# A change to a kernel

A Trainium2 kernel in raw Bass. Each change is traced through the code before it is run; then its result is given, and at the end why.

## The inputs

From the reference program:

~~~python
kernel_name = 'mk_seq_preln_d1_jaxref_r8_a2981b'
_drawn_inputs = setup_inputs
def setup_inputs(seed: int=0):
    np.random.seed(seed)
    _w = jnp.asarray
    def _L0_attn_setup():
        import jax, jax.numpy as jnp
        import numpy as np
        D_K, D_MODEL, NUM_HEADS = (64, 128, 16)
        def _xavier(key, shape):
            fan_in, fan_out = (shape[-2], shape[-1])
            limit = float(np.sqrt(6.0 / (fan_in + fan_out)))
            return jax.random.uniform(key, shape, jnp.float32, -limit, limit)
        key = jax.random.key(seed)
        kx, kq, kk, kv, ko = jax.random.split(key, 5)
        x = jax.random.normal(kx, (2, 256, D_MODEL), dtype=jnp.float32)
        w_q = _xavier(kq, (NUM_HEADS, D_MODEL, D_K))
        w_k = _xavier(kk, (NUM_HEADS, D_MODEL, D_K))
        w_v = _xavier(kv, (NUM_HEADS, D_MODEL, D_K))
        w_o = _xavier(ko, (NUM_HEADS * D_K, D_MODEL))
        return {'x': x, 'w_q': w_q, 'w_k': w_k, 'w_v': w_v, 'w_o': w_o}
    _L0_attn_in = _L0_attn_setup()
    def _L0_ffn_setup():
        import math
        import jax, jax.numpy as jnp
        import numpy as np
        B, S, D, F, E = (8, 256, 128, 512, 8)
        CAPACITY_FACTOR = 1.0
        key = jax.random.key(seed)
        k1, k2, k3, k4 = jax.random.split(key, 4)
        x = jax.random.normal(k1, (B, S, D), dtype=jnp.float32)
        Wr = jax.random.normal(k2, (D, E), dtype=jnp.float32) * (1.0 / math.sqrt(D))
        W1 = jax.random.normal(k3, (E, D, F), dtype=jnp.float32) * (1.0 / math.sqrt(D))
        W2 = jax.random.normal(k4, (E, F, D), dtype=jnp.float32) * (1.0 / math.sqrt(F))
        return {'x': x, 'Wr': Wr, 'W1': W1, 'W2': W2}
    _L0_ffn_in = _L0_ffn_setup()
    _d = {'L0_attn_x': _L0_attn_in['x'], 'L0_attn_w_q': _L0_attn_in['w_q'], 'L0_attn_w_k': _L0_attn_in['w_k'], 'L0_attn_w_v': _L0_attn_in['w_v'], 'L0_attn_w_o': _L0_attn_in['w_o'], 'L0_ffn_Wr': _L0_ffn_in['Wr'], 'L0_ffn_W1': _L0_ffn_in['W1'], 'L0_ffn_W2': _L0_ffn_in['W2']}
    _x0 = _d['L0_attn_x']
    _d['L0_attn_x'] = jax.random.normal(jax.random.fold_in(jax.random.key(seed), 1), (4, 1024, 128), dtype=_x0.dtype)
    del _x0
    return _d
def setup_inputs(seed=0):
    import zlib
    import numpy as np
    out = dict(_drawn_inputs(seed))
    spreads = {}
    factors = {}
    for name, (base, spread) in spreads.items():
        noise = np.random.default_rng([zlib.crc32(name.encode()), seed]).standard_normal(out[name].shape)
        drawn = base * np.exp(spread * noise) if base else spread * noise
        out[name] = jnp.asarray(drawn.astype(out[name].dtype))
    for name, factor in factors.items():
        out[name] = (out[name] * factor).astype(out[name].dtype)
    return out
~~~

## The kernel

This version passes the check below. Parts that the changes do not touch are left out, as marked.

~~~python
from contextlib import ExitStack
import concourse.bass as bass
from concourse import mybir
F32 = mybir.dt.float32
F32R = mybir.dt.float32r
I32 = mybir.dt.int32
U32 = mybir.dt.uint32
BF16 = mybir.dt.bfloat16
ALU = mybir.AluOpType
ACT = mybir.ActivationFunctionType
AX_X = mybir.AxisListType.X
P = 128
HALF = 512
EPS = 1e-5
OCTS = 4
def block_kernel(nc, x_in, w_q, w_k, w_v, w_o, w_r, w_1, w_2, out):
    B, S, D = x_in.shape
    H, _, DK = w_q.shape
    E, _, F = w_1.shape
    T = B * S
    TT = T // P
    QT = S // P
    KT = S // P
    HT = HALF // P
    PAIRS = B * H // 2
    HALVES = 2 * PAIRS
    HP = H // 2
    CAP = -(-T // E)
    FC = F // P
    ST = CAP // P
# ... lines 31 to 33 left out
    assert D == P and 2 * DK == P and 2 * HALF == S and CAP == HALF and PAIRS % 2 == 0 and KT == 8
# ... lines 35 to 40 left out
    W = D + 2
    slots_d = nc.dram_tensor("tokens_by_slot", (E * CAP, W), F32, kind="Internal").ap()
    out_rows = out.rearrange("b s d -> (b s) d")
    with ExitStack() as ctx:
        def sb(name, shape, dt=F32):
            return ctx.enter_context(nc.sbuf_tensor(name, shape, dt))
        def sem(name):
            return ctx.enter_context(nc.semaphore(name))
        x2 = sb("x2", [P, TT * W])[:, :].rearrange("p (t w) -> p t w", w=W)
        ring = sb("ring", [P, KT * S])
        ident = sb("ident", [P, P])
# ... lines 52 to 56 left out
        h_rows = sb("h_rows", [P, QT, D])
# ... lines 58 to 68 left out
        with ExitStack() as later:
            def sb_later(name, shape, dt=F32):
                return later.enter_context(nc.sbuf_tensor(name, shape, dt))
            w1_sb = sb_later("w1", [P, E * F])
            w2_sb = sb_later("w2", [P, FC * E * D])
            w1_high, w1_low = (sb_later(n, [P, E * F], F32R) for n in ("w1_high", "w1_low"))
            xeT_high, xeT_low = ([sb_later(f"{n}{i}", [P, HALF], F32R) for i in range(2)]
                                 for n in ("xeT_high", "xeT_low"))
            rT = [sb_later(f"rT{i}", [P, FC * HALF]) for i in range(2)]
            ye = [sb_later(f"ye{i}", [P, HALF]) for i in range(2)]
        keysA = [[sb(f"keysA{i}{p}", [P, S], F32R) for p in range(2)] for i in range(2)]
        queriesA = [[sb(f"queriesA{i}{p}", [P, S], F32R) for p in range(2)] for i in range(2)]
        keysB = [[sb(f"keysB{i}{p}", [KC, S], F32R) for p in range(2)] for i in range(2)]
        queriesB = [[sb(f"queriesB{i}{p}", [KC, S], F32R) for p in range(2)] for i in range(2)]
        hT = sb("hT", [P, 2 * S])
        h2T = hT[:, 0:S]
        wst = [sb(f"wst{i}", [P, 6 * DK]) for i in range(2)]
        wo = [sb(f"wo{i}", [P, D]) for i in range(3)]
        h_high, h_low = (sb(n, [P, S], F32R) for n in ("h_high", "h_low"))
        w_high, w_low = ([sb(f"{n}{i}", [P, 4 * DK], F32R) for i in range(2)] for n in ("w_high", "w_low"))
        qk_high, qk_rest = ([sb(f"{n}{i}", [P, HALF], F32R) for i in range(2)] for n in ("qk_high", "qk_rest"))
        V = sb("V", [P, 5 * KT * P])
        wv = sb("wv", [P, 4 * P])
        wv_high, wv_low = (sb(n, [P, 4 * P], F32R) for n in ("wv_high", "wv_low"))
        acc = [sb(f"acc{i}", [P, S]) for i in range(2)]
# ... lines 94 to 99 stand in the diff
        XE = min(E, KT * S // (ST * W))
        def xe(e):
            at = (e % XE) * ST * W
            return ring[:, at:at + ST * W].rearrange("p (n w) -> p n w", w=W)
        def P_tile(kt, p):
            at = (2 * kt + p) * HALF
            return ring[:, at:at + HALF]
        def P_both(kt):
            return ring[:, kt * S:(kt + 1) * S]
        ps_w = ctx.enter_context(nc.psum_tensor("ps_w", [P, 2 * S], F32))
        ps_m = [ctx.enter_context(nc.psum_tensor(f"ps_m{i}", [P, S], F32)) for i in range(2)]
        ps_s = [ps_w[:, i * HALF:(i + 1) * HALF] for i in range(3)]
        ps_z = ps_w[:, 3 * HALF:4 * HALF]
        lent_qk, lent_turn = ps_m[1][:, 0:HALF], ps_m[1][:, HALF:S]
        lent_out, lent_max = ps_m[0][:, 0:HALF], ps_m[0][:, HALF:S]
        x_first = sem("x_first")
        keys_filled = sem("keys_filled")
        first_cast = sem("first_cast")
        first_cast_by_dve = sem("first_cast_by_dve")
        first_copied = sem("first_copied")
        first_key_low = sem("first_key_low")
        first_low = sem("first_low")
        first_placed = [sem(f"first_placed{g}") for g in range(2)]
        x_loaded = [sem(f"x_loaded{b}") for b in range(B)]
# ... lines 124 to 133 left out
        residual_ready = sem("residual_ready")
        h_turned = sem("h_turned")
# ... lines 136 to 140 left out
        qk_done = sem("qk_done")
        qk_cast = sem("qk_cast")
        key_direct = sem("key_direct")
        qk_low = sem("qk_low")
        high_placed = [sem(f"high_placed{i}") for i in range(2)]
        low_placed = [sem(f"low_placed{i}") for i in range(2)]
        wv_loaded = sem("wv_loaded")
        wv_high_split = sem("wv_high_split")
        wv_low_split = sem("wv_low_split")
        v_done = sem("v_done")
        v_copied = sem("v_copied")
        m_done = [sem(f"m_done{p}") for p in range(2)]
        maxed = sem("maxed")
        c_turned = sem("c_turned")
        c_copied = sem("c_copied")
        c_placed = sem("c_placed")
        scores_ready = sem("scores_ready")
        exp_done = sem("exp_done")
        pv_done = sem("pv_done")
        summed = sem("summed")
        sums_done = sem("sums_done")
        sums_copied = sem("sums_copied")
        z_copied = sem("z_copied")
        recip_done = sem("recip_done")
        spread = [sem(f"spread{h}") for h in range(2)]
# ... lines 166 to 171 stand in the diff
        end_added = sem("end_added")
        end_turned = sem("end_turned")
        end_copied = sem("end_copied")
        blank_ready = sem("blank_ready")
        row_numbers = sem("row_numbers")
        slots_cleared = sem("slots_cleared")
        w1_loaded = sem("w1_loaded")
        w2_loaded = sem("w2_loaded")
        centre_ready = sem("centre_ready")
        wr_made = sem("wr_made")
        wr_ready = sem("wr_ready")
        w1_centred = sem("w1_centred")
        h2_turned = sem("h2_turned")
        h2T_ready = sem("h2T_ready")
        logits_done = sem("logits_done")
        shifted = sem("shifted")
        route_exp = sem("route_exp")
        onehot_ready = sem("onehot_ready")
        totals_ready = sem("totals_ready")
        ranks_done = sem("ranks_done")
        ranks_read = sem("ranks_read")
        index_ready = sem("index_ready")
        scattered = [sem(f"scattered{b}") for b in range(B)]
        residual_stored = sem("residual_stored")
        xe_loaded = [sem(f"xe_loaded{i}") for i in range(XE)]
# ... lines 197 to 206 left out
        def h_tok(b):
            return h_rows[:, :, :]
        def hT_of(b, g):
            at = (b % 2) * S + g * HALF
            return hT[:, at:at + HALF]
        def x_tiles(b, t0=0, nt=QT):
            return x2[:, b * QT + t0:b * QT + t0 + nt, 0:D]
        def x_tile(b, t):
            return x2[:, b * QT + t, 0:D]
        def turn_bank(b, g):
            return ps_s[g] if b == 0 else lent_turn
        def sums_bank(j, h):
            return lent_qk if (j, h) == (LAST, 0) else ps_s[2]
        end_heads = [[[lent_max, lent_turn]] * 2, [[lent_max, lent_turn], ps_s[0:2]]]
# ... lines 221 to 227 left out
        def qk_bank(j, use):
            return {(1, 0): ps_s[2], (1, 2): lent_turn}.get((j, use), lent_qk)
# ... lines 230 to 236 left out
        LAST = PAIRS - 1
# ... lines 238 to 245 left out
        def out_no(j, h):
            return 2 * j + h + 1 if j < LAST - 2 else 2 * (LAST - 2) + 2 * h + j - (LAST - 2) + 1
        def in_order(engine, pair):
            for j in range(PAIRS):
                pair(j, j % 2, j // HP)
        SPLIT_IN = {0: 0}
        SPLIT_IN.update((HP * b - 2, b) for b in range(1, B))
        def early(j, ahead):
            b, odd = divmod(j + ahead + 3, GROUP)
            return b if odd == 0 and 1 <= b < B else None
        GROUP = 4
        GROUPS = PAIRS // GROUP
        IN_LAST = {0: [(0, lent_max), (1, lent_out)], 1: [(2, lent_turn)], 2: [(3, lent_max), (4, lent_out)],
                   3: [(5, lent_turn)]}
        IN_FIRST = {0: [(6, lent_max), (7, lent_out)]}
        def single_values(j):
            return j < GROUP
        def value_tiles(j, oct):
            g, i = divmod(j, GROUP)
            if i == GROUP - 1 and g + 1 < GROUPS:
                return [(g + 1, t, bank) for t, bank in IN_LAST[oct]]
            return [(g, t, bank) for t, bank in IN_FIRST.get(oct, [])] if i == 0 and g > 0 else []
        def values_no(g, t):
            return KT * g + t + 1
        def place_of(j):
            g, i = divmod(j, GROUP)
            return 0 if g % 2 == 1 and i == GROUP - 1 else 1 + i
        def V_of(j, kt, p):
            at = (place_of(j) * KT + kt) * P + p * DK
            return V[:, at:at + DK]
        def loads_of(j):
            k = j // 2
# ... lines 278 to 283 stand in the diff
        ROUTED = [(b, 0, QT) for b in range(B - 1)] + [(B - 1, g * HT, HT) for g in range(2)]
        def part_of(u):
            b, t0, nt = ROUTED[u]
            return slice(b * QT + t0, b * QT + t0 + nt)
        def hot_of(u):
            t = part_of(u)
            return hot_b[:, t.start * E:t.stop * E]
        def steps_of(u, bank):
            nt = ROUTED[u][2]
            return [bank[:, k * QT * E:(k * QT + nt) * E].rearrange("p (t e) -> p t e", e=E) for k in range(3)]
        def known(j, *which):
            return j in which
        @block.sync
        def _(sp):
            for g in range(2):
                sp.dma_start(x_tiles(0, g * HT, HT),
                             x_t[0][:, g * HT:(g + 1) * HT, :]).then_inc(x_loaded[0] if g else x_first, 16)
            def load_tokens(b):
                sp.dma_start(x_tiles(b), x_t[b]).then_inc(x_loaded[b], 16)
            def load_weights(j, par):
                hp = j % HP
                view = wst[par][:, 0:4 * DK].rearrange("p (h t k) -> p h t k", h=2, t=2)
                if j == 0:
                    view = wst[par][:, 0:4 * DK].rearrange("p (t h k) -> p h t k", h=2, t=2)
                sp.dma_start(view[:, :, 0, :], wq_d[:, 2 * hp:2 * hp + 2, :]).then_inc(w_loaded[par], 16)
# ... lines 309 to 320 left out
            def load_wo(j):
                sp.dma_start(wo[j % 3][:, :].rearrange("p (o d) -> p o d", o=1),
                             wo_d[:, j % HP:j % HP + 1, :]).then_inc(wo_loaded[j % 3], 16)
# ... lines 324 to 356 left out
            def place(j, par, use):
                half, p = divmod(use, 2)
# ... lines 359 to 390 left out
            def pair(j, par, b):
# ... lines 392 to 416 left out
                if j >= 3:
                    sp.wait_ge(wo_done, out_no(j - 3, 1))
# ... lines 419 to 421 left out
                if j > HP and j % HP == 2:
                    store_residual(j // HP - 1)
            def store_residual(b):
                if b < B - 1:
                    sp.wait_ge(wo_added, 2 * HP * (b + 1))
                else:
                    sp.wait_ge(end_added, QT)
                sp.dma_start(out_t[b], x_tiles(b)).then_inc(residual_stored, 16)
            place_first()
            in_order(sp, pair)
# ... lines 432 to 434 left out
            for c in range(FC):
                sp.dma_start(w2_sb[:, c * E * D:(c + 1) * E * D].rearrange("p (e d) -> p e d", e=E),
# ... lines 437 to 448 left out
        def _(pool):
            pool.wait_ge(dve_consts, 2)
            pool.affine_select(out=ident[:, :], in_=ident[:, :], compare_op=ALU.is_equal, fill=0.0,
# ... lines 452 to 467 left out
            def inverse_root(n):
                v, y, t = (roots[:, n, k, :] for k in range(3))
                pool.wait_ge(moments_ready, 2 * n + 2)
                then(pool.tensor_scalar(v, moments[:, n, :, 1], EPS, None, ALU.add))
                then(pool.tensor_scalar(y.bitcast(I32), v.bitcast(I32), -0.5, float(0x5F3759DF), ALU.mult, ALU.add))
                for step in range(3):
                    then(pool.tensor_tensor(t, y, y, ALU.mult))
                    then(pool.tensor_tensor(t, t, v, ALU.mult))
                    then(pool.tensor_scalar(t, t, -0.5, 1.5, ALU.mult, ALU.add))
# ... lines 477 to 480 left out
                pool.tensor_scalar(t, t, -1.0, 0.0, ALU.mult, ALU.add).then_inc(root_ready, 1)
            def residual(b):
                pool.wait_ge(h_ready, 2 * b + 2)
                pool.tensor_tensor(x_tiles(b), x_tiles(b), h_tok(b), ALU.add).then_inc(residual_ready, 1)
# ... lines 485 to 525 left out
            def add_up(j, h, kt):
# ... lines 527 to 534 left out
                pool.tensor_tensor(acc[h][:, :], before, P_both(kt), ALU.add).then_inc(summed, 1)
            def pair(j, par, b):
                for h in range(2):
                    for kt in range(1, KT - LAST_BY_PE if known(j, LAST) and h == 1 else KT):
# ... lines 539 to 542 left out
                        if early(j, 0) is not None and (h, kt) == (0, 1):
                            inverse_root(early(j, 0))
                        if early(j, -1) is not None and (h, kt) == (0, 1):
                            residual(early(j, -1))
                        if routed(j, "b") is not None and (h, kt) == (0, 1):
                            inverse_root(B + routed(j, "b"))
                        if known(j, HP) and (h, kt) == (0, 1):
                            number_rows()
                        if routed(j, "d") is not None and h == 1 and kt % 2 == 1:
# ... lines 552 to 554 left out
                        if routed(j, "e") is not None and (h, kt) == (0, 1):
                            scatter(routed(j, "e"), range(4, QT))
                        add_up(j, h, kt)
            in_order(pool, pair)
# ... lines 559 to 561 left out
            for e in range(E):
                for n in range(ST):
                    pool.wait_ge(ye_ready, e * ST + n + 1)
                    pool.indirect_dma_start(
                        out=out_rows, in_=ye[e % 2][:, n * D:(n + 1) * D], in_offset=None,
# ... lines 567 to 569 left out
        def _(act):
            def copy_hT(b, g):
                n = 2 * b + g
                act.wait_ge(h_turned, n + 1)
# ... lines 574 to 579 left out
            def copy_h2T(b, g):
# ... lines 581 to 583 left out
                act.activation(h2T[:, g * HALF:(g + 1) * HALF], lent_turn, ACT.Copy).then_inc(h2T_ready, 1)
# ... lines 585 to 594 left out
            def first_norm(b, g):
                act.wait_ge(residual_ready, b)
                act.wait_ge(h_turned, 2 * b)
                normalise(b, b, g, lambda t: h_tok(b)[:, t, :], h_ready)
            def end_copy(h, k):
                at = (2 * h + k) * 2 * P
                act.wait_ge(end_turned, 2 * h + k + 1)
                act.activation(h2T[:, at:at + 2 * P], end_turns[k][:, 0:2 * P], ACT.Copy).then_inc(end_copied, 1)
            def copy_wr():
                act.wait_ge(wr_made, 1)
                act.activation(wr_c[:, :], lent_turn[:, 0:E], ACT.Copy).then_inc(wr_ready, 1)
# ... lines 606 to 630 left out
            def split_high_tokens(b, g):
                act.wait_ge(hT_ready, 2 * b + g + 1)
                if b > 0:
                    act.wait_ge(qk_done, 4 * HP * b - 2 + 2 * g)
# ... lines 635 to 637 left out
            def copy_v(j, par, half, bank):
                act.wait_ge(v_done, 2 * j + half + 1)
                at = place_of(j) * KT * P + half * HALF
                act.activation(V[:, at:at + HALF], bank, ACT.Copy).then_inc(v_copied, 1)
# ... lines 642 to 646 left out
            def copy_v_tile(g, t, bank):
                act.wait_ge(pv_done, OCTS * (GROUP * g - 1))
                act.wait_ge(v_done, values_no(g, t))
                at = 1 - g % 2
                act.activation(V[:, :].rearrange("p (s k c) -> p s k c", s=5, k=KT)[:, at:at + GROUP, t, :],
# ... lines 652 to 655 left out
            def copy_z(j, h):
                act.wait_ge(pv_done, 2 * (2 * j + h) + 2)
                if j >= 2:
                    act.wait_ge(wo_done, out_no(j - 2, h))
# ... lines 660 to 678 left out
            def pair(j, par, b):
                nxt = 1 - par
                last = known(j, LAST)
                for oct in range(OCTS):
# ... lines 683 to 710 left out
                    if early(j, 0) is not None and oct >= 2:
                        copy_hT(early(j, 0), oct - 2)
                    if routed(j, "c") is not None and oct < 2:
# ... lines 714 to 724 left out
                    if early(j, 0) is not None and oct < 2:
# ... lines 726 to 728 left out
                    if routed(j, "c") is not None and oct == 3:
# ... lines 730 to 744 left out
            in_order(act, pair)
# ... lines 746 to 762 left out
            ps_t = [lent_qk, lent_turn]
# ... lines 764 to 774 left out
        def _(dve):
            dve.memset(ident[:, :], 1.0).then_inc(dve_consts, 1)
# ... lines 777 to 784 left out
            def third_order(v, y, t):
                then(dve.tensor_tensor(t, y, y, ALU.mult))
                then(dve.tensor_tensor(t, t, v, ALU.mult))
                then(dve.scalar_tensor_tensor(out=t, in0=t, scalar=-10.0 / 3.0, in1=t, op0=ALU.add, op1=ALU.mult))
                then(dve.scalar_tensor_tensor(out=y, in0=t, scalar=5.0, in1=y, op0=ALU.add, op1=ALU.mult))
            def second_order(v, y, t):
# ... lines 791 to 793 left out
                return dve.scalar_tensor_tensor(out=y, in0=t, scalar=1.5 * left, in1=y, op0=ALU.add, op1=ALU.mult)
# ... lines 795 to 806 left out
            def inverse_root(n, c):
                v, y, t = (roots[:, n, k, c] for k in range(3))
                dve.wait_ge(moments_ready, 2 * n + -(-c.stop // HT))
                then(dve.tensor_scalar(v, moments[:, n, c, 1], EPS, None, ALU.add))
                then(dve.tensor_scalar(y.bitcast(I32), v.bitcast(I32), -0.5, float(0x5F3759DF), ALU.mult, ALU.add))
# ... lines 812 to 828 left out
            def second_moments(b, g):
                dve.wait_ge(wo_added, 2 * HP * (b + 1))
                find_moments(B + b, b, g)
            def choose(u, bank):
# ... lines 833 to 840 left out
                then(dve.scalar_tensor_tensor(out=marked, in0=same, scalar=-float(E), in1=iota_e[:, 0:nt, :],
                                              op0=ALU.mult, op1=ALU.add))
# ... lines 843 to 845 left out
            def add_totals(u):
                dve.wait_ge(onehot_ready, u + 1)
                with nc.allow_low_precision(reason="counts of at most eight tiles are exact"):
                    dve.tensor_reduce(totals[:, u, :], hot_of(u).rearrange("p (t e) -> p e t", e=E), AX_X,
                                      ALU.add).then_inc(totals_ready, 1)
            def find_slots(u, bank):
# ... lines 852 to 857 left out
                then(dve.tensor_reduce(rank, kept, AX_X, ALU.add))
                dve.tensor_scalar(past, rank, float(CAP), float(E * CAP), ALU.is_ge, ALU.mult)
                then(dve.scalar_tensor_tensor(out=slot, in0=first_e, scalar=float(CAP), in1=rank,
                                              op0=ALU.mult, op1=ALU.add))
                dve.scalar_tensor_tensor(out=scatter_at[:, t], in0=past, scalar=float(E * CAP), in1=slot,
                                         op0=ALU.add, op1=ALU.add).then_inc(ranks_read, 1)
            def find_shares(u):
# ... lines 865 to 867 left out
                then(dve.tensor_reduce(total, ex[:, part_of(u), :], AX_X, ALU.add))
                then(dve.reciprocal(total, total))
                dve.wait_ge(ranks_read, u + 1)
                dve.tensor_tensor(x2[:, part_of(u), D], total, roots[:, B + b, 1, t0:t0 + nt],
                                  ALU.mult).then_inc(index_ready, 1)
            def low_qk(j, use):
                s = use % 2
                if not (j == 1 and use < 2):
                    dve.wait_ge(low_placed[s], 32 * (2 * (j - 1) + use // 2))
                dve.wait_ge(qk_cast, 4 * (j - 1) + use + 1)
                dve.tensor_tensor(qk_rest[s][:, :], qk_bank(j, use), qk_high[s][:, :].bitcast(F32),
                                  ALU.subtract).then_inc(qk_low, 1)
            def cast_first(done, bank, to, c):
                dve.wait_ge(qk_done, done)
                dve.tensor_copy(to[0][1][DK:P, c], bank[DK:P, :]).then_inc(first_cast_by_dve, 1)
            def reduce_max(v, h, qt, p):
                dve.wait_ge(m_done[p], v + 1)
                dve.tensor_reduce(mxw[h][:, p * HT + qt:p * HT + qt + 1], ps_m[p][:, :], AX_X, ALU.max).then_inc(maxed, 1)
            def recip(j, h, quarter):
                c = slice(quarter * P, (quarter + 1) * P)
                dve.wait_ge(sums_copied, sums_no(j, h))
                dve.reciprocal(sums[:, c], sums[:, c]).then_inc(recip_done, 1)
            def scale_z(j, h):
                if joint(j):
                    dve.wait_ge(spread[h], 64 * (j + 1))
                else:
                    dve.wait_ge(recip_done, 4 * sums_no(j, h))
                dve.wait_ge(z_copied, 2 * j + h + 1)
                by = by_sums[h] if joint(j) else sums
                dve.tensor_tensor(z[j % 2][h][:, :], by[:, :], z[j % 2][h][:, :], ALU.mult).then_inc(z_ready, 1)
# ... lines 898 to 905 stand in the diff
                turned = end_sums[h].rearrange("p (t k c) -> p t k c", t=HT, k=2)[:, :, :, 0]
                dve.reciprocal(end_scale[:, h, :, :], turned).then_inc(end_inverse, 1)
                dve.wait_ge(end_inverse, h + 1)
                for k in range(2):
                    tiles = range(h * HT + 2 * k, h * HT + 2 * k + 2)
                    dve.wait_ge(end_out, HT if h == 0 else tiles[-1] + 1)
                    for t in tiles:
                        c = slice((t - h * HT) * P, (t - h * HT + 1) * P)
                        ins = dve.scalar_tensor_tensor(out=x_tile(b, t), in0=end_heads[h][k][0][:, c],
                                                       scalar=end_scale[:, h, t - h * HT, 0:1], in1=x_tile(b, t),
                                                       op0=ALU.mult, op1=ALU.add)
                    then(ins)
                    for t in tiles:
                        c = slice((t - h * HT) * P, (t - h * HT + 1) * P)
                        dve.scalar_tensor_tensor(out=x_tile(b, t), in0=end_heads[h][k][1][:, c],
                                                 scalar=end_scale[:, h, t - h * HT, 1:2], in1=x_tile(b, t),
                                                 op0=ALU.mult, op1=ALU.add).then_inc(end_added, 1)
                for t in range(h * HT, (h + 1) * HT):
                    dve.wait_ge(end_added, t + 1)
                    ins = dve.bn_stats(moment_parts[:, t, :], x_tile(b, t))
                then(ins)
                for t in range(h * HT, (h + 1) * HT):
                    ins = dve.bn_aggr(moments[:, n, t, :], moment_parts[:, t, :])
                then(ins)
            def end_root(h):
                n, c = 2 * B - 1, slice(h * HT, (h + 1) * HT)
                v, y, t = (roots[:, n, k, c] for k in range(3))
                then(dve.tensor_scalar(v, moments[:, n, c, 1], EPS, None, ALU.add))
                then(dve.tensor_scalar(y.bitcast(I32), v.bitcast(I32), -0.5, float(0x5F3759DF), ALU.mult, ALU.add))
# ... lines 935 to 942 left out
                dve.wait_ge(root_ready, B + b if b < B - 1 else B + u)
                e = ex[:, t, :]
                dve.tensor_tensor(e, e, wide(roots[:, B + b, 1, t0:t0 + nt], nt), ALU.mult).then_inc(shifted, 1)
            def pair(j, par, b):
                nxt = 1 - par
                first, last = known(j, 0), known(j, LAST)
                for oct in range(OCTS):
                    v = 8 * j + 6 + 2 * oct
                    h, qt = (1, 2) if oct == 0 else (0, 2 * oct - 2) if oct < 3 else (1, 0)
                    if not (last and oct >= 2):
                        vh, vqt = ((1, 1), (1, 3), (0, 1), (0, 3))[oct]
                        reduce_max(v - 1, vh, vqt, 1)
                        reduce_max(v - 1, vh, vqt, 0)
                    if oct == 2 and last:
                        scale_z(j - 1, 1)
                    if oct == 1 and not first:
                        recip(j - 1, 1, 0)
                    if oct == 3 and known(j, LAST - 1):
                        recip(j, 0, 0)
                    if last and oct == 3:
                        end_half(0)
                    if first and oct == 0:
                        low_qk(1, 1)
                    if oct < 2 and not last:
# ... lines 967 to 972 stand in the diff
                        recip(j - 1, 1, 1)
                    if oct == 3 and known(j, LAST - 1):
                        recip(j, 0, 1)
                    if routed(j, "c") is not None and oct == 2:
                        choose(routed(j, "c"), lent_turn)
                        shift(routed(j, "c"))
                    if routed(j, "d") is not None and oct == 0:
                        find_slots(routed(j, "d"), lent_turn)
                        find_shares(routed(j, "d"))
                    both = routed(j, "c") is not None or known(j, LAST - 1)
                    if j >= 2 and not last:
                        if oct == 0 or oct == 2 and not both:
                            scale_z(j - 2, oct // 2)
                        if oct == 0 and both:
                            scale_z(j - 2, 1)
                    if last and oct == 0:
                        scale_z(j - 2, 1)
                        scale_z(j - 1, 0)
                    if oct == 2 and not (first or last or both):
                        recip(j - 1, 1, 3)
                    if not (last and oct >= 1):
                        if oct in (1, 3) and not (first and oct == 1):
                            dve.wait_ge(c_turned, 2 * j + (1 if oct == 1 else 2))
                        reduce_max(v, h, qt, 1)
# ... lines 997 to 1006 left out
                    if early(j, 1) is not None and oct in (0, 2):
                        first_moments(early(j, 1), oct // 2)
                    if routed(j, "a") is not None and oct in (0, 2):
                        second_moments(routed(j, "a"), oct // 2)
                    if routed(j, "c") is not None and oct == 2:
                        add_totals(routed(j, "c"))
                    if known(j, 2) and oct == 1:
                        dve.tensor_scalar(centre[:, :], ident[:, :], -1.0 / D, None, ALU.add).then_inc(centre_ready, 1)
# ... lines 1015 to 1023 left out
            in_order(dve, pair)
# ... lines 1025 to 1038 left out
            ps_t = [lent_qk, lent_turn]
            def finish(e, tiles):
                if e >= 2:
                    dve.wait_ge(stored[e % 2], 16 * ST * (e // 2))
                for n in tiles:
                    dve.wait_ge(down_done, e * ST + n + 1)
                    dve.scalar_tensor_tensor(out=ye[e % 2][:, n * D:(n + 1) * D], in0=down_bank(n),
                                             scalar=xe(e)[:, n, D:D + 1], in1=xe(e)[:, n, 0:D],
                                             op0=ALU.mult, op1=ALU.add).then_inc(ye_ready, 1)
# ... lines 1048 to 1069 left out
        def _(pe):
            pe.wait_ge(consts, 3)
            pe.wait_ge(dve_consts, 4)
            def spin(times, bank=ps_z):
                for _ in range(times):
                    pe.matmul(bank[:, 0:P], ident[:, :], ident[:, :], start=True, stop=True)
            def turn_h(b, g):
                pe.wait_ge(h_ready, 2 * b + g + 1)
                for i in range(HT):
                    mm = pe.transpose(turn_bank(b, g)[:, i * P:(i + 1) * P], h_tok(b)[:, HT * g + i, :], ident[:, :])
                mm.then_inc(h_turned, 1)
            def project_qk(j, par, use, b):
                half, p = divmod(use, 2)
                w, c = slice(p * P, (p + 1) * P), slice(half * HALF, (half + 1) * HALF)
                bank = qk_bank(j, use)
                if known(j, 1):
                    pe.wait_ge(w_loaded[par], 48)
                    mm = pe.matmul(bank, wst[par][:, w], hT[:, c], start=True, stop=True)
                else:
# ... lines 1089 to 1092 left out
                    mm = pe.matmul(bank, w_high[par][:, w], h_high[:, c], start=False, stop=True)
                mm.then_inc(qk_done, 1)
            def project_v(j, par, half, b, bank):
                pe.wait_ge(w_loaded[par], loads_of(j))
                for i in range(HT):
                    t = b * S + half * HALF + i * P
                    mm = pe.matmul(bank[:, i * P:(i + 1) * P], hT[:, t:t + P],
                                   wst[par][:, 4 * DK:6 * DK], start=True, stop=True)
                mm.then_inc(v_done, 1)
            def project_tile(g, t, bank):
                b, c = GROUP * g // HP, slice(t * P, (t + 1) * P)
# ... lines 1104 to 1111 left out
            def max_scores(v, par, h, qt):
                at = h * HALF + qt * P
                pe.wait_ge(maxed, 2 * v)
                for kh in range(2):
                    for p in (1, 0):
                        r = slice(p * DK, (p + 1) * DK)
                        mm = pe.matmul(ps_m[p][:, kh * HALF:(kh + 1) * HALF], queriesA[par][p][r, at:at + P],
                                       keysA[par][p][r, kh * HALF:(kh + 1) * HALF], start=True, stop=True)
                        if kh == 1:
                            mm.then_inc(m_done[p], 1)
            def first_visit(v, p):
                at, r = v * P, slice(p * DK, (p + 1) * DK)
                if v > 0:
                    pe.wait_ge(maxed, 2 * v - p)
                for kh in range(2):
                    mm = pe.matmul(ps_m[p][:, kh * HALF:(kh + 1) * HALF], queriesA[0][p][r, at:at + P],
                                   keysA[0][p][r, kh * HALF:(kh + 1) * HALF], start=True, stop=True)
                mm.then_inc(m_done[p], 1)
# ... lines 1130 to 1144 left out
            def turn_max(j, h, bank):
                pe.wait_ge(maxed, 8 * (2 * j + h) + 8)
                pe.transpose(bank[0:2 * HT, 0:P], mxw[h][:, :], ident[:, :]).then_inc(c_turned, 1)
# ... lines 1148 to 1165 left out
            def values(j, par, oct):
# ... lines 1167 to 1173 left out
                for i in range(4):
                    kt = 4 * (oct % 2) + i
                    pe.wait_ge(exp_done, 2 * UNITS * j + 8 * oct + 2 * i + 2)
                    for p in range(2):
                        mm = pe.matmul(ps_z[p * DK:(p + 1) * DK, :],
                                       V_of(j, kt, p), P_tile(kt, p),
                                       start=(kt == 0), stop=(kt == KT - 1))
                mm.then_inc(pv_done, 1)
            def sums_by_pe(j, h, tiles):
                for kt in tiles:
                    for p in range(2):
                        pe.matmul(sums_bank(j, h)[p * DK:(p + 1) * DK, :], ones[:, :], P_tile(kt, p),
                                  start=(kt == KT - LAST_BY_PE), stop=False)
            def softmax_sums(j, h, by_pe=0):
                bank = sums_bank(j, h)
                pe.wait_ge(summed, 7 * (2 * j + h) + 7 - by_pe)
                if joint(j):
                    for p in range(2):
                        for half in range(2):
                            at = p * DK + half * DK // 2
                            mm = pe.matmul(bank[at:at + DK // 2, :], ones[:, 0:DK // 2],
                                           acc[half][:, p * HALF:(p + 1) * HALF], start=True, stop=True)
                    mm.then_inc(sums_done, 1)
                    return
                for p in range(2):
                    mm = pe.matmul(bank[p * DK:(p + 1) * DK, :], ones[:, :], acc[h][:, p * HALF:(p + 1) * HALF],
                                   start=(by_pe == 0), stop=True)
                mm.then_inc(sums_done, 1)
            def project_out(j, h, bank):
                pe.wait_ge(wo_loaded[j % 3], 16 * (j // 3) + 16)
# ... lines 1204 to 1213 stand in the diff
                for i in range(HT):
                    mm = pe.transpose(lent_turn[:, i * P:(i + 1) * P], x_tile(b, HT * g + i), ident[:, :])
                mm.then_inc(h2_turned, 1)
            def make_logits(u, bank, tiles):
                b, t0, nt = ROUTED[u]
                pe.wait_ge(wr_ready, 1)
                if b < B - 1:
                    pe.wait_ge(h2T_ready, 2 * b + 2)
                else:
                    if u == B:
                        pe.wait_ge(ranks_read, B)
                    pe.wait_ge(end_copied, (t0 + tiles[-1]) // 2 + 1)
                for t in tiles:
                    mm = pe.matmul(bank[:, t * E:(t + 1) * E], h2T[:, (t0 + t) * P:(t0 + t + 1) * P], wr_c[:, :],
                                   start=True, stop=True)
                if tiles[-1] == nt - 1:
                    mm.then_inc(logits_done, 1)
            def end_turn_sums(h):
                pe.wait_ge(sums_copied, sums_no(LAST, h))
                if h == 1:
                    pe.wait_ge(z_copied, HALVES)
                for i in range(HT):
                    mm = pe.transpose(end_sums[h][:, i * P:(i + 1) * P], sums[:, i * P:(i + 1) * P], ident[:, :])
                mm.then_inc(sums_turned, 1)
            def end_project(h, tiles):
                pe.wait_ge(wo_loaded[LAST % 3], 16 * (LAST // 3) + 16)
                pe.wait_ge(z_copied, 2 * LAST + h + 1)
                for i in tiles:
                    for p in range(2):
                        r = slice(p * DK, (p + 1) * DK)
                        mm = pe.matmul(end_heads[h][i // 2][p][:, i * P:(i + 1) * P], z[LAST % 2][h][r, i * P:(i + 1) * P], wo[LAST % 3][r, :],
                                       start=True, stop=True)
                    mm.then_inc(end_out, 1)
            def end_turn(h, k):
# ... lines 1248 to 1250 left out
                for i in range(2):
                    mm = pe.transpose(end_turns[k][:, i * P:(i + 1) * P],
                                      x_tile(B - 1, h * HT + 2 * k + i), ident[:, :])
                mm.then_inc(end_turned, 1)
            def count_ranks(u, bank):
# ... lines 1256 to 1261 left out
                for t in range(nt - 1):
                    one = hot_of(u)[:, t * E:(t + 1) * E].rearrange("p (o e) -> p o e", o=1)
                    mm = pe.matmul(made[:, t + 1:nt, :], ones_b[:, :], one.to_broadcast([P, nt - 1 - t, E]),
                                   start=False, stop=(u == 0 and t == nt - 2), skip_group_check=True)
                for w in range(u):
                    mm = pe.matmul(made, ones_b[:, :], totals[:, w:w + 1, :].to_broadcast([P, nt, E]),
                                   start=False, stop=(w == u - 1), skip_group_check=True)
                mm.then_inc(ranks_done, 1)
            def pair(j, par, b):
                nxt = 1 - par
                first, last = known(j, 0), known(j, LAST)
                next_b, second_b = (j + 1) // HP, (j + 2) // HP
                for oct in range(OCTS):
                    all_out = 16 * j + 12 + 4 * oct
                    turn = (early(j, 0), oct - 2) if early(j, 0) is not None and oct >= 2 else None
# ... lines 1277 to 1281 left out
                            pe.wait_ge(sums_copied, sums_no(j, 0))
                        scores(j, par, oct, k)
                    if not last and oct < 2:
                        pe.wait_ge(maxed, all_out - 1)
                        project_qk(j + 1, nxt, 1 if first and oct == 0 else 2 + oct, next_b)
                    if oct >= 2 and not known(j, LAST - 1, LAST):
                        pe.wait_ge(maxed, all_out - 1)
                        project_qk(j + 2, par, oct - 2, second_b)
                    if last and oct == 3:
                        end_turn_sums(0)
                        end_project(0, range(HT))
                    if c is not None and oct == 2:
                        pe.wait_ge(maxed, all_out - 1)
                        make_logits(c, lent_turn, range(0, HT))
                    scores(j, par, oct, 3)
                    tiles = value_tiles(j, oct)
                    for made in tiles:
                        if made[2] is lent_max:
                            pe.wait_ge(maxed, all_out)
                            project_tile(*made)
                    scores(j, par, oct, 4)
                    if not (last and oct >= 2):
                        pe.wait_ge(maxed, all_out)
                    if oct in (0, 2) and single_values(j + 1):
                        project_v(j + 1, nxt, oct // 2, next_b, lent_out)
# ... lines 1307 to 1312 stand in the diff
                        project_qk(1, 1, 2, 0)
                    if turn is not None:
                        turn_h(*turn)
                    if c is not None and oct < 2:
                        turn_h2(c, oct)
                    if known(j, B) and oct == 0:
                        pe.wait_ge(wr_loaded, 16)
                        pe.wait_ge(centre_ready, 1)
                        pe.matmul(lent_turn[:, 0:E], centre[:, :], wr[:, :], start=True, stop=True).then_inc(wr_made, 1)
                    if c is not None and oct == 2:
                        make_logits(c, lent_turn, range(HT, QT))
                    if routed(j, "d") is not None and oct == 0:
                        count_ranks(routed(j, "d"), lent_turn)
                    if oct == 1:
                        turn_max(j, 1, lent_max)
                    if not last and oct == 3:
                        turn_max(j + 1, 0, lent_max)
                    for k in range(5, 8):
                        scores(j, par, oct, k)
                    v = 8 * j + 6 + 2 * oct
                    visits = not (last and oct >= 1)
                    if visits:
                        if not last and oct < 2:
                            pe.wait_ge(qk_low, 4 * j + 3 + oct)
                        if oct >= 2 and not known(j, LAST - 1, LAST):
                            pe.wait_ge(qk_low, 4 * (j + 1) + oct - 1)
                        if oct in (0, 2) and single_values(j + 1):
                            pe.wait_ge(v_copied, 2 * (j + 1) + oct // 2 + 1)
                        for g, t, _ in tiles:
                            pe.wait_ge(v_copied, values_no(g, t))
                        if outputs(j, oct) is not None:
# ... lines 1344 to 1349 stand in the diff
                            pe.wait_ge(wr_ready, 1)
                        if c is not None and oct == 2:
                            pe.wait_ge(onehot_ready, c + 1)
                        if routed(j, "d") is not None and oct == 0:
                            pe.wait_ge(ranks_read, routed(j, "d") + 1)
                        if oct in (1, 3):
                            pe.wait_ge(c_copied, 2 * j + 2 + oct // 2)
                        if oct == 1:
                            highs_placed(j + 1)
                        if oct == 3:
                            later_highs_placed(j + 1)
                    def visit(v, second):
                        if oct == 0:
                            max_scores(v, par, 1, 2 + second)
                        elif oct < 3:
                            max_scores(v, nxt, 0, 2 * oct - 2 + second)
                        else:
                            max_scores(v, nxt, 1, second)
                    if visits:
                        visit(v, 0)
                    if last and oct == 3:
                        end_turn(0, 0)
                        end_turn(0, 1)
                    values(j, par, oct)
                    if oct == 0 and not first:
# ... lines 1375 to 1416 left out
            in_order(pe, pair)
            pe.wait_ge(wo_added, 2 * LAST)
# ... lines 1419 to 1439 left out
            ps_t = [lent_qk, lent_turn]
            def turn_tokens(e):
# ... lines 1442 to 1444 left out
                for i in range(ST):
                    mm = pe.transpose(ps_t[e % 2][:, i * P:(i + 1) * P], xe(e)[:, i, 0:D], ident[:, :])
                mm.then_inc(xe_turned, 1)
            def down(e):
                for st in range(ST):
# ... lines 1450 to 1452 left out
                    for c in range(FC):
                        if st == 0:
                            pe.wait_ge(relu_done[c % 2], FC // 2 * e + c // 2 + 1)
                        mm = pe.matmul(down_bank(st),
                                       rT[e % 2][:, c * HALF + st * P:c * HALF + (st + 1) * P],
                                       w2_sb[:, (c * E + e) * D:(c * E + e + 1) * D], start=(c == 0), stop=(c == FC - 1))
                    mm.then_inc(down_done, 1)
# ... lines 1460 to 1502 left out
~~~

## The check

Each version is built for the chip and then run in the instruction-level simulator with its race detector on. The run must end, and the outputs must be finite and agree with the reference within bounds. A version can fail by a data race, a semaphore race, a deadlock, NaN or inf, wrong values, a read of memory that it has not written, or a refusal by the build. The simulator fills memory that was never written with NaN and refuses most reads of bytes that still belong to an earlier tile.

## Change 1, to the kernel above

~~~diff
--- before.py
+++ after.py
@@ -94,6 +94,7 @@
         z = [[sb(f"z{i}{h}", [P, HALF]) for h in range(2)] for i in range(2)]
         by_sums = [sb(f"by_sums{h}", [P, HALF]) for h in range(2)]
         sums = sb("sums", [P, HALF])
+        outT = h_rows[:, :, :].rearrange("p t d -> p (t d)")
         mxw = [sb(f"mxw{i}", [P, 2 * HT]) for i in range(2)]
         mxt = [sb(f"mxt{i}", [2 * HT, P], F32R) for i in range(2)]
         ones = sb("ones", [P, DK])
@@ -166,6 +167,8 @@
         z_ready = sem("z_ready")
         wo_done = sem("wo_done")
         wo_added = sem("wo_added")
+        back_turned = sem("back_turned")
+        back_added = sem("back_added")
         sums_turned = sem("sums_turned")
         end_inverse = sem("end_inverse")
         end_out = sem("end_out")
@@ -278,6 +281,11 @@
             return 48 * min(k + 1, GROUP // 2) + 32 * max(k + 1 - GROUP // 2, 0)
         ROUTE_FROM = PAIRS - 10
         assert all(ROUTE_FROM + 2 * b >= HP * (b + 1) + 1 for b in range(1, B - 1)) and ROUTE_FROM + 2 * B + 2 <= PAIRS
+        def transposed(j):
+            return 0 < j // HP < B - 1 and j % HP < HP - 1
+        def back(j, oct):
+            b, pair = divmod(j - HP - 1, HP)
+            return (b, oct - 1) if pair == 0 and 0 < b < B - 1 and oct in (1, 2) else None
         def routed(j, role):
             b, odd = divmod(j - ROUTE_FROM - "abcd-e".index(role), 2)
             return b if odd == 0 and 0 <= b < B - 1 else None
@@ -898,8 +906,28 @@
             def add_out(j, h, bank):
                 b = j // HP
                 dve.wait_ge(wo_done, out_no(j, h))
+                if transposed(j):
+                    at = outT[:, h * HALF:(h + 1) * HALF]
+                    if j % HP > 0:
+                        dve.wait_ge(wo_added, out_no(j, h) - 2)
+                        dve.tensor_tensor(at, bank, at, ALU.add).then_inc(wo_added, 1)
+                    else:
+                        if b == 1:
+                            dve.wait_ge(residual_ready, B)
+                            dve.wait_ge(h_turned, 2 * B)
+                        else:
+                            dve.wait_ge(back_turned, 2 * b - 2)
+                        dve.tensor_copy(at, bank).then_inc(wo_added, 1)
+                    return
+                if 0 < b < B - 1:
+                    dve.wait_ge(back_added, 2 * b + h - 1)
                 at = x_tiles(b, h * HT, HT)
                 dve.tensor_tensor(at, bank.rearrange("p (t d) -> p t d", d=D), at, ALU.add).then_inc(wo_added, 1)
+            def add_back(b, g):
+                dve.wait_ge(back_turned, 2 * b + g - 1)
+                dve.wait_ge(residual_ready, b + 1)
+                at = x_tiles(b, g * HT, HT)
+                dve.tensor_tensor(at, lent_turn.rearrange("p (t d) -> p t d", d=D), at, ALU.add).then_inc(back_added, 1)
             def end_half(h):
                 n, b = 2 * B - 1, B - 1
                 dve.wait_ge(sums_turned, h + 1)
@@ -967,6 +995,8 @@
                         low_qk(j + 1, 2 + oct)
                     if oct >= 2 and not known(j, LAST - 1, LAST):
                         low_qk(j + 2, oct - 2)
+                    if back(j, oct) is not None:
+                        add_back(*back(j, oct))
                     if outputs(j, oct) is not None:
                         add_out(*outputs(j, oct), lent_out)
                     if oct == 1 and not first:
@@ -1204,10 +1234,19 @@
                 pe.wait_ge(z_ready, 2 * j + h + 1)
                 if known(j, LAST - 2, LAST - 1) and (j, h) != (LAST - 2, 0):
                     pe.wait_ge(wo_added, out_no(j, h) - 1)
+                if transposed(j):
+                    pe.matmul(bank, wo[j % 3][:, :], z[j % 2][h][:, :], start=True, stop=True).then_inc(wo_done, 1)
+                    return
                 for i in range(HT):
                     mm = pe.matmul(bank[:, i * P:(i + 1) * P], z[j % 2][h][:, i * P:(i + 1) * P], wo[j % 3][:, :],
                                    start=True, stop=True)
                 mm.then_inc(wo_done, 1)
+            def turn_back(b, g):
+                pe.wait_ge(wo_added, 2 * HP * (b + 1) - 2)
+                for i in range(g * HT, (g + 1) * HT):
+                    mm = pe.transpose(lent_turn[:, (i - g * HT) * P:(i - g * HT + 1) * P],
+                                      outT[:, i * P:(i + 1) * P], ident[:, :])
+                mm.then_inc(back_turned, 1)
             def turn_h2(b, g):
                 pe.wait_ge(wo_added, 2 * HP * (b + 1))
                 pe.wait_ge(residual_ready, b + 1)
@@ -1307,6 +1346,8 @@
                     for made in tiles:
                         if made[2] is not lent_max:
                             project_tile(*made)
+                    if back(j, oct) is not None:
+                        turn_back(*back(j, oct))
                     if outputs(j, oct) is not None:
                         project_out(*outputs(j, oct), lent_out)
                     if first and oct == 0:
@@ -1344,6 +1385,9 @@
                             pe.wait_ge(wo_added, out_no(*outputs(j, oct)))
                         if turn is not None:
                             pe.wait_ge(hT_ready, 2 * turn[0] + turn[1] + 1)
+                        if back(j, oct) is not None:
+                            b, g = back(j, oct)
+                            pe.wait_ge(back_added, 2 * b + g - 1)
                         if c is not None and oct < 2:
                             pe.wait_ge(h2T_ready, 2 * c + oct + 1)
                         if known(j, B) and oct == 0:
~~~

### Trace

**Step 1. Hunks in order.**
- `outT`: a flat [128, 1024] fp32 view of `h_rows`. No bytes are added.
- `back_turned`, `back_added`: two new semaphores.
- `transposed(j)`, `back(j, oct)`: predicates on pair number.
- DVE `add_out`: transposed pairs add `lent_out` into `outT`. Other pairs of batches 1 and 2 gain a `back_added` wait.
- DVE `add_back`: reads `lent_turn` and updates `x_tiles(b)`.
- DVE `pair`: `add_back` is placed before `add_out`.
- PE `project_out`: one matmul with the operands swapped. New `turn_back` transposes `outT` into `lent_turn`.
- PE `pair`: `turn_back` is placed before `project_out`, with a `back_added` wait before the visit.

**Step 2. Constants and predicates.** B=4, S=1024, HP=8, PAIRS=32, QT=8, HT=4, HALF=512. `transposed(j)` holds for j = 8..14 and 16..22. `back` holds where j-9 is 8b: j=17 (b=1) and j=25 (b=2), with oct 1 giving g=0 and oct 2 giving g=1. Pairs 15 and 23 stay direct. Each middle batch thus has seven transposed pairs, one turn back and one direct pair.

**Step 3. Is the swapped matmul right and legal?** `pe.matmul(bank, wo[j % 3][:, :], z[j % 2][h][:, :], ...)` has stationary [128 (head, k), 128 d] and moving [128, 512]. The result is `wo.T @ z`, or [d, token], 512 fp32 columns in `lent_out`, which is `ps_m[0][:, 0:HALF]`: exactly one bank. Both operands are fp32 from `sb`. The old form gave token rows for tile i from `z[..., i*P:(i+1)*P]`, so column h*512 + i*128 + r of `outT` is token r of tile h*HT+i. `turn_back` for g transposes columns i*P with i in g*4..g*4+3 and places them at (i-4g)*P, and `add_back` adds those to `x_tiles(b, g * HT, HT)`. The layouts agree.

**Step 4. Is `h_rows` still in use when `outT` is first written?** `h_tok(b)` is the same buffer for every batch. `early(j, 0)` is b where j+3 = 4b, so tokens are turned at j = 1, 5, 9. `residual(3)` runs on Pool where j+2 = 12, at j=10. The first transposed output is pair 8. `scale_z(8, 0)` runs in DVE pair 10, oct 0, after that oct's `add_out` slot, so the output cannot be added before j=10, oct 1. Pool may still be reading then. The code has `dve.wait_ge(residual_ready, B)` and `dve.wait_ge(h_turned, 2 * B)`. One increment per `residual(b)` makes 4 the last one, and `turn_h(3, 1)` makes 8. ACT's writes precede both through `h_ready`. Both halves take these waits since the branch does not depend on h.

**Step 5. Can that new wait hang?** `residual(3)` stands at (h, kt) = (0, 1), before Pool's first `add_up` of pair 10. It needs `h_ready` 8, and batch 3 is normalised around j=9 after `residual_ready` 3 and `h_turned` 6. Nothing printed makes it depend on DVE work of j=10 after oct 1. No cycle appears.

**Step 6. The accumulation.** `out_no(9, 0)` is 19, and the wait is for 17, which is `out_no(8, 0)`, the copy into the same half. For (9, 1) it is 20 and 18. The last, (22, 1), is 46 and waits for 44 = `out_no(21, 1)`. All are below LAST-2 = 29, so the simple form of `out_no` holds. The VectorE read-after-write that the Trainium skill's VectorE page says needs a semaphore has one.

**Step 7. `turn_back` counts.** For b=1, `wo_added` ≥ 2·8·2-2 = 30 = `out_no(14, 1)`. For b=2, it is 46 = `out_no(22, 1)`. Every transposed add of the batch is complete. Could the threshold need something issued later on DVE? Pair 14 is output during pair 16, and pair 22 during pair 24, where `both` scales both halves in oct 0. Both come before octs 1 of pairs 17 and 25. The body of `outputs` is left out, so its exact octs are not visible. `scale_z` one oct earlier and the use of `lent_out` by values in even octs fit octs 1 and 3.

**Step 8. Order of `add_back` and the direct pair.** `back_turned` runs 1, 2, 3, 4 and `2 * b + g - 1` gives 1, 2 for b=1 and 3, 4 for b=2. `back_added` matches. `add_out(15, 0)` waits for `back_added` 1. In oct 1 of pair 17, `add_back(1, 0)` stands before `add_out` on DVE, and `turn_back` before `project_out` on PE. `add_out(15, 1)` waits for 2, given in oct 2. Its z is scaled by `scale_z(15, 1)` in oct 2, after that oct's `add_out` slot, so it can only be output later. For pair 25, `both` is false (c falls on 24, 26, 28), so the same argument holds with 3 and 4. No wait precedes its own producer.

**Step 9. Reuse of `outT` by batch 2.** The copy for pair 16 waits for `back_turned` ≥ 2·2-2 = 2, so both halves have been read by PE before either is overwritten at j=18. This closes the write-after-read.

**Step 10. Is `lent_turn` free?** It is the upper bank of `ps_m[1]`. Before `turn_back` stands `pe.wait_ge(maxed, all_out)`, where all_out = 2v covers both reductions of every visit up to v-1. Afterwards `pe.wait_ge(back_added, 2 * b + g - 1)` stands before `visit(v, 0)`. Other users: value tiles use it only when j%4 is 3; `turn` is absent at 17 and 25; `c` is absent at both; `count_ranks` falls at j=25, oct 0, and `ranks_read` is awaited before that oct's visit. `project_out` uses a `ps_m[0]` bank and `turn_max` its other one, while DVE reads `lent_turn`; these are different banks, which the PSUM page requires. Lines 1277 to 1281 and 1375 to 1416 are left out.

**Step 11. Name shadowing.** `b, g = back(j, oct)` rebinds the parameter `b` of PE's `pair`, from 2 to 1 at j=17. Printed later uses take `next_b`, `second_b`, j and `nxt`; `visit` does not read b. Both extra names are computed before the loop. Apart from its own `back_added` wait, no printed line reads the altered b; the left-out lines cannot be judged.

**Step 12. Readers of the finished `x_tiles`.** `store_residual(1)` at j=18 waits for 32, and `second_moments(1)` and `turn_h2(1)` for the same. The increment to 32 is `add_out(15, 1)`, behind `back_added` 2, so all adds are included. For batch 2 the count is 48 behind 4. `add_back` also awaits `residual_ready` b+1, ordering it after Pool's write.

**Step 13. Other matters.** The sum is regrouped in fp32, so differences are rounding only; a routed expert could change only at a near tie. Whether a left-out line keeps other data in `h_rows` after j=10 (the blank tile behind `blank_ready`, for instance) cannot be seen.

**Step 14. Weighing.** No printed line gives a fault. The riskiest new access is the first `tensor_copy` into `h_rows` at j=10, closed by `dve.wait_ge(residual_ready, B)` with `h_turned` 2B. The remaining doubt is in left-out lines: `outputs`, late uses of `b`, and other users of `h_rows`. The forecast is that the version should pass.

Verdict before the run: it passes the check (chance of passing: 86 in 100).

### Result

The version passed the check. It also gave the right result on a Trainium2 chip.

## Why change 1 passed

A near version deadlocked:

~~~text
DeadlockException: Deadlock detected!
simulate(): machine quiescent with 7 timeline(s) still parked — deadlock:
  Core 0: DVE waits for an instruction of its own.
  Core 0: DVE is stuck at I-9155 (TensorTensor, kernel.py:925): back_added (Sem166) is 0 and must be >= 1. DVE I-9174 (TensorTensor, kernel.py:930) would add 1, but comes 11 instructions after this wait, on the same engine; 3 more instructions would add to it.
  Core 0: PL is stuck at I-2724 (EventSemaphore, just before kernel.py:543): exp_done (Sem153) is 560 and must be >= 564. ACT I-6034 (Activation, kernel.py:686) would add 1, but comes 3 instructions after I-6029, where ACT is stuck; 463 more instructions would add to it.
[cut]
~~~

From that version to this one:

~~~diff
--- before.py
+++ after.py
@@ -286,5 +286,5 @@
         def back(j, oct):
             b, pair = divmod(j - HP - 1, HP)
-            return (b, oct - 2) if pair == 0 and 0 < b < B - 1 and oct >= 2 else None
+            return (b, oct - 1) if pair == 0 and 0 < b < B - 1 and oct in (1, 2) else None
         def routed(j, role):
             b, odd = divmod(j - ROUTE_FROM - "abcd-e".index(role), 2)
~~~

The easiest place to break is pair 17, where DVE both adds the turned batch 1 back and adds the first direct output. The printed `add_out` makes (15, 0) wait for `back_added` ≥ 2·1+0-1 = 1. `add_back(1, 0)` supplies that on the same engine, so it must be issued first. The predicate `(b, oct - 1) ... oct in (1, 2)` places it in oct 1, and the DVE body calls `add_back` before `add_out`. On PE, `turn_back` likewise stands before `project_out`.

The near version used `oct - 2` with `oct >= 2`, so g=0 fell in oct 2. Its message says DVE I-9155 needs `back_added` ≥ 1 while it is 0, and that I-9174, 11 instructions later on DVE itself, would add it. Three more would follow, which makes the four `add_back` calls. The stalled Pool and ACT are likely consequences.

The deciding rule comes from the code and the message: an engine takes its instructions in order, so a wait cannot be met by a later instruction of that engine. The Trainium skill's PSUM page calls the VectorE queue strict FIFO. For g=1, `scale_z(15, 1)` follows the add slot of oct 2, so output (15, 1) comes later than `add_back(1, 1)`. The chip run also gave the right result.

The trace in hindsight. Step 8 decided it: it placed `add_back` ahead of `add_out` in oct 1 of pair 17 and recounted both semaphores as 1, 2, 3, 4. Step 7 inferred octs 1 and 3 for `outputs`, whose body is left out; the near version's message agrees with oct 1 for (15, 0). Steps 10, 11 and 13 left doubts on unprinted lines: other users of `lent_turn`, late reads of the rebound `b`, other data in `h_rows`. The simulator pass settles these for the check, and the correct chip result shows no harm in that run.

To carry over. When a change adds a same-engine wait on a semaphore that a newly scheduled step of that engine increments, list both by loop slot, and confirm for the first and last use that the increment is issued before the wait.
